# A change to a kernel

A Trainium2 kernel in raw Bass. Each change is traced through the code before it is run; then its result is given, and at the end why.

## The inputs

From the reference program:

~~~python
kernel_name = 'mk_lm_tower_d2_tok_ids1024_r4_e3ac26'
~~~

The reference program's inputs, by name, type and shape:

~~~text
x: int32 [2, 1024]
L0_tok_emb_table: float32 [64, 179]
L0_tok_proj_w: float32 [77, 2112]
L0_tok_proj_b: float32 [77]
L0_tok_window: float32 [64]
L0_attn_gamma: float32 [256]
L0_attn_beta: float32 [256]
L0_attn_f_in_w: float32 [1024, 256]
L0_attn_f_conv_w: float32 [512, 1, 4]
L0_attn_f_conv_b: float32 [512]
L0_attn_f_xproj_w: float32 [48, 512]
L0_attn_f_dt_w: float32 [512, 16]
L0_attn_f_dt_b: float32 [512]
L0_attn_f_A_log: float32 [512, 16]
L0_attn_f_D: float32 [512]
L0_attn_f_out_w: float32 [256, 512]
L0_attn_b_in_w: float32 [1024, 256]
L0_attn_b_conv_w: float32 [512, 1, 4]
L0_attn_b_conv_b: float32 [512]
L0_attn_b_xproj_w: float32 [48, 512]
L0_attn_b_dt_w: float32 [512, 16]
L0_attn_b_dt_b: float32 [512]
L0_attn_b_A_log: float32 [512, 16]
L0_attn_b_D: float32 [512]
L0_attn_b_out_w: float32 [256, 512]
L0_ffn_W: float32 [256, 256]
L0_ffn_b: float32 [256]
L0_ffn_lora_down: float32 [4, 100]
L0_ffn_lora_up: float32 [50, 4]
L0_ffn_down_aux: float32 [100, 256]
L0_ffn_up_aux: float32 [256, 50]
L1_attn_wq: float32 [256, 256]
L1_attn_wk: float32 [256, 256]
L1_attn_wv: float32 [256, 256]
L1_ffn_w1: float32 [1024, 256]
L1_ffn_b1: float32 [1024]
L1_ffn_w2: float32 [256, 1024]
L1_ffn_b2: float32 [256]
~~~

## The kernel

This version passes the check below. Parts that the changes do not touch are left out, as marked.

~~~python
from contextlib import ExitStack
import concourse.bass as bass
from concourse import mybir
ALU = mybir.AluOpType
ACT = mybir.ActivationFunctionType
F32 = mybir.dt.float32
I32 = mybir.dt.int32
F16 = mybir.dt.float16
FP8 = mybir.dt.float8e4
AX_X = mybir.AxisListType.X
P = 128
BATCH, SEQ = 2, 1024
TOK = BATCH * SEQ
TILES = TOK // P
DM = 256
KD = DM // P
VOCAB = 64
NFFT = 64
FREQ = NFFT // 2 + 1
FRAMES = 1 + SEQ // NFFT
NFR = BATCH * FRAMES
EMB = int(DM * 0.7)
ENC = DM - EMB
DI = 2 * DM
MI = DI // P
NST = 16
RANK = 16
CHUNK = 512
# ... lines 29 to 34 stand in the diff
RING = UNR
AHEAD = 2
BANK = 512
FR_BANK = BANK // (2 * FREQ)
FR_BANKS = -(-NFR // FR_BANK)
LOW = RANK + 2 * NST
BIAS_ROW, ZERO_ROW = 64, 96
# ... lines 42 to 49 left out
CHUNKS = [(b, d, h) for b in range(BATCH) for d, h in ((0, 0), (0, 1), (1, 1), (1, 0))]
NCH = len(CHUNKS)
# ... lines 52 to 55 left out
def tower(nc, x, out, stop_after=None):
    g = x.__getitem__
    ctx = ExitStack()
    with ctx:
        def sb(name, shape, dt=F32, where=ctx):
            return where.enter_context(nc.sbuf_tensor(name, shape, dt))
        def sem(name):
# ... lines 63 to 72 stand in the diff
        bank = [psum[:, i, :] for i in range(8)]
        mamba = ExitStack()
        normT = sb("normT", [P, KD, TOK], where=mamba)
        in_w = sb("in_w", [P, 2, KD, 2 * DI], where=mamba)
        out_w = sb("out_w", [P, 2, MI, DM], where=mamba)
        xp_w = sb("xp_w", [P, 2, MI, LOW], where=mamba)
        row_w = sb("row_w", [ZERO_ROW + 1, 2, DI], where=mamba)
        low = sb("low", [BIAS_ROW + 1, STEP], where=mamba)
        conv_w = sb("conv_w", [P, 2, MI, 4], where=mamba)
        a_neg = sb("a_neg", [P, 2, NST, MI], where=mamba)
# ... lines 83 to 88 stand in the diff
        vocab_row = sb("vocab_row", [NFFT, VOCAB], I32, where=front)
        vocab_col = sb("vocab_col", [VOCAB, 1], where=front)
        dft = sb("dft", [NFFT, 2 * FREQ], where=front)
        dft_win = sb("dft_win", [NFFT, 2 * FREQ], where=front)
        window = sb("window", [NFFT, 1], where=front)
        frame_hot = sb("frame_hot", [NFFT, NFR, VOCAB], where=front)
        squares = sb("squares", [VOCAB, NFR, 2 * FREQ], where=front)
        mag = sb("mag", [VOCAB, NFR, FREQ], where=front)
        proj_w = sb("proj_w", [VOCAB, FREQ, ENC], where=front)
# ... lines 98 to 109 stand in the diff
        dtu_s = sb("dtu_s", [P, 2, MI, CHUNK], where=mamba)
        u_pre = sb("u_pre", [P, MI, CHUNK + 4], where=mamba)
        state = sb("state", [P, UNR, MI, CHUNK], where=mamba)
        b_bc = sb("b_bc", [P, 2, CHUNK], where=mamba)
        c_bc = sb("c_bc", [P, 2, CHUNK], where=mamba)
        carry = sb("carry", [P, NST, MI], where=mamba)
        gated = sb("gated", [P, MI, CHUNK], where=mamba)
        bc_dram = nc.dram_tensor("bc_scratch", [2, 2 * NST, CHUNK], F32, kind="Internal").ap()
        mamba.close()
        tail = ctx.enter_context(ExitStack())
        w1 = sb("w1", [P, KD, HID], where=tail)
        cos = sb("cos", [P, SEQ], where=tail)
        sin = sb("sin", [P, SEQ], where=tail)
        wq = sb("wq", [P, KD, DM], where=tail)
        wk = sb("wk", [P, KD, DM], where=tail)
        wv = sb("wv", [P, KD, DM], where=tail)
        lin_w = sb("lin_w", [P, KD, DM], where=tail)
# ... lines 127 to 144 left out
        xT = sb("xT", [P, 2, KD, CHUNK], where=tail)
        rope = sb("rope", [P, 2, 4, CHUNK], where=tail)
        qT = sb("qT", [P, BATCH, KD, SEQ], where=tail)
        kT = sb("kT", [P, BATCH, KD, SEQ], where=tail)
# ... lines 149 to 151 left out
        peak = sb("peak", [P, 2], where=tail)
        neg_peak = sb("neg_peak", [P, 2], where=tail)
        total = sb("total", [P, 2], where=tail)
        inv_total = sb("inv_total", [P, 2], where=tail)
# ... lines 156 to 161 stand in the diff
        spectrum_ready = sem("spectrum_ready")
        squared = sem("squared")
        power_ready = sem("power_ready")
        mag_ready = sem("mag_ready")
        enc_ready = sem("enc_ready")
        enc_copied = sem("enc_copied")
        hot_ready = sem("hot_ready")
        interp_ready = sem("interp_ready")
        embedded = sem("embedded")
        embed_used = sem("embed_used")
        norm_step = sem("norm_step")
        std_ready = sem("std_ready")
        eps_ready = sem("eps_ready")
        norm1_ready = sem("norm1_ready")
        norm_ready = sem("norm_ready")
        transposed = sem("transposed")
        norm_copied = sem("norm_copied")
        weights_ready = sem("weights_ready")
        a_exp = sem("a_exp")
        diag_ready = sem("diag_ready")
# ... lines 182 to 185 left out
        conv_done = sem("conv_done")
        z_tanh = sem("z_tanh")
        u_tanh = sem("u_tanh")
        z_gated = sem("z_gated")
        u_gated = sem("u_gated")
        x_projected = sem("x_projected")
        low_copied = sem("low_copied")
        bc_stored = sem("bc_stored")
        dt_projected = sem("dt_projected")
        dt_soft = sem("dt_soft")
        dt_ready = sem("dt_ready")
# ... lines 197 to 200 left out
        drive_ready = sem("drive_ready")
        scanned = sem("scanned")
        carried = sem("carried")
        weighted_ready = sem("weighted_ready")
        reduced = sem("reduced")
# ... lines 206 to 236 left out
        attended = sem("attended")
        attn_added = sem("attn_added")
        hid_done = sem("hid_done")
        hid_ready = sem("hid_ready")
# ... lines 241 to 250 stand in the diff
        def chunk_start(c):
            b, _, h = CHUNKS[c]
            return b * SEQ + h * CHUNK
        def step_at(c, j):
# ... lines 255 to 260 stand in the diff
            return sum(-(-key_banks(x) // 4) for x in range(a))
        def xt_users(eng, r):
            kind, g = ROUNDS[r]
            if kind == "lin":
                eng.wait_ge(lin_done, 2 * (g + 1))
            elif kind == "qkv":
                eng.wait_ge(v_done, 2 * (g + 1))
            else:
                eng.wait_ge(hid_done, MH * (g + 1))
        def attns_before(r):
            at_ = PLAN.index(ROUNDS[r])
            return QT * sum(1 for s in PLAN[:at_] if s[0] == "attn")
        block = ctx.enter_context(nc.Block())
# ... lines 274 to 281 stand in the diff
                sp.dma_start(dst, src).then_inc(front_loaded, 16)
            sp.dma_start(ident[:, :], g("ident")).then_inc(mamba_loaded, 16)
            sp.dma_start(affine[:, 0, :], g("gamma")).then_inc(mamba_loaded, 16)
            sp.dma_start(affine[:, 1, :], g("beta")).then_inc(mamba_loaded, 16)
            for d, n in enumerate("fb"):
                sp.dma_start(in_w[:, d, :, :], g(n + "_in_w").rearrange("(k p) n -> p k n", p=P)).then_inc(mamba_loaded, 16)
                sp.dma_start(conv_w[:, d, :, :], g(n + "_conv_w").rearrange("(m p) k -> p m k", p=P)).then_inc(mamba_loaded, 16)
                sp.dma_start(row_w[BIAS_ROW:BIAS_ROW + 1, d, :], g(n + "_conv_b")).then_inc(mamba_loaded, 16)
                sp.dma_start(xp_w[:, d, :, :], g(n + "_xproj_w").rearrange("(m p) n -> p m n", p=P)).then_inc(mamba_loaded, 16)
                sp.dma_start(row_w[0:LOW + 1, d, :], g(n + "_dt_w")).then_inc(mamba_loaded, 16)
                sp.dma_start(a_neg[:, d, :, :], g(n + "_A_log").rearrange("p (n m) -> p n m", m=MI)).then_inc(mamba_loaded, 16)
                sp.dma_start(d_skip[:, d, :], g(n + "_D")).then_inc(mamba_loaded, 16)
                sp.dma_start(out_w[:, d, :, :], g(n + "_out_w").rearrange("(m p) n -> p m n", p=P)).then_inc(mamba_loaded, 16)
            def load_state(c, j, q):
                n = UNR * j + q
                for i, (dst, loaded, used) in enumerate(((b_bc, b_loaded, drive_ready),
                                                         (c_bc, c_loaded, weighted_ready))):
                    sp.wait_ge(used, NST * c + n - 2 + 1 + AHEAD)
# ... lines 300 to 302 left out
            for c in range(NCH):
                sp.wait_ge(bc_stored, 16 * STEPS * (c + 1) + ONE)
# ... lines 305 to 309 left out
            sp.wait_ge(z_projected, STEPS * NCH)
            for dst, src in ((up_aux[:, :], g("up_aux")), (down_aux[:, :], g("down_aux")),
# ... lines 312 to 320 left out
                sp.dma_start(dst, src).then_inc(tail_early, 16)
            sp.wait_ge(resid_added, 2 * NCH)
            sp.dma_start(mask[:, :], g("mask")).then_inc(tail_late, 16)
            sp.dma_start(w2[:, :, :], g("w2").rearrange("(m p) n -> p m n", p=P)).then_inc(tail_late, 16)
            o = out.rearrange("(t p) d -> p t d", p=P)
            for h in range(TILES // 2):
                sp.wait_ge(mlp_added, h + 1)
                sp.dma_start(o[:, 2 * h:2 * h + 2, :], resid[:, 2 * h:2 * h + 2, :]).then_inc(stored, 16)
# ... lines 329 to 343 stand in the diff
                pool.wait_ge(u_gated, STEPS * c + j + 1 + ONE)
                pool.tensor_tensor(dtu_s[:, s, :, at(off, STEP)], dt_s[:, s, :, at(off, STEP)],
                                   u_s[:, s, :, at(off, STEP)], ALU.mult).then_inc(dtu_ready, 1)
            def drive(c, j, q):
                n = NST * c + UNR * j + q
                pool.wait_ge(b_loaded[q % 2], 16 * ((NST * c + q) // 2 + 1 + (UNR // 2) * j))
                pool.wait_ge(reduced, n - UNR + 1 + RING)
                pool.tensor_tensor(state[:, q, :, :], dtu_s[:, slot_of(c), :, :],
                                   b_bc[:, q % 2, :].unsqueeze(1).to_broadcast([P, MI, CHUNK]),
                                   ALU.mult).then_inc(drive_ready, 1)
# ... lines 354 to 362 left out
            for c in range(NCH):
                pool.wait_ge(dtu_ready, STEPS * (c + 1))
# ... lines 365 to 373 left out
            for r, (kind, g_) in enumerate(ROUNDS):
                if kind == "lin":
                    pool.wait_ge(tail_norm, 4 * (r + 1))
                    for t in range(4 * g_, 4 * g_ + 4):
                        pool.tensor_tensor(resid[:, t, :], resid[:, t, :], lin_b[:, :],
                                           ALU.add).then_inc(bias_added, 1)
                if kind == "lin" and g_ == 3:
                    pool.tensor_copy(w2_q[:, :, :], w2[:, :, :], saturate=False).then_inc(quantised, 1)
                if kind == "qkv":
                    b, at_ = g_ // 2, (g_ % 2) * CHUNK
                    for w, dst in enumerate((qT, kT)):
                        pool.wait_ge(rope_mul, 8 * g_ + 4 * (w + 1))
                        pool.tensor_tensor(dst[:, b, 0, at_:at_ + CHUNK], rope[:, w, 0, :], rope[:, w, 1, :],
                                           ALU.add).then_inc(rope_add, 1)
                        pool.tensor_tensor(dst[:, b, 1, at_:at_ + CHUNK], rope[:, w, 2, :], rope[:, w, 3, :],
                                           ALU.subtract).then_inc(rope_add, 1)
        @block.tensor
        def _(pe):
            pe.wait_ge(frame_ready, 2)
            for f in range(NFR):
                k, r = divmod(f, FR_BANK)
                mm = pe.matmul(bank[k][0:VOCAB, 2 * FREQ * r:2 * FREQ * (r + 1)], frame_hot[:, f, :],
                               dft_win[:, :], start=True, stop=True)
# ... lines 397 to 425 stand in the diff
                for m in range(MI):
                    for k in range(KD):
                        mm = pe.matmul(dst[:, m * STEP:(m + 1) * STEP],
                                       in_w[:, d, k, first + m * P:first + (m + 1) * P],
                                       normT[:, k, at(tok, STEP)], start=(k == 0), stop=(k == KD - 1))
                return mm
            def project_u(c, j):
                pe.wait_ge(low_copied, STEPS * c + j + ONE)
                project(c, j, U_BANK, 0).then_inc(u_projected, 1)
            def project_z(c, j):
                pe.wait_ge(dt_ready, STEPS * c + j + ONE)
                project(c, j, Z_BANK, DI).then_inc(z_projected, 1)
            def convolve(c, j):
                s, d = STEPS * c + j, CHUNKS[c][1]
                pe.wait_ge(u_copied, s + 1)
                off = step_at(c, j)
                for m in range(MI):
                    pe.matmul(U_BANK[:, m * STEP:(m + 1) * STEP], row_w[BIAS_ROW:BIAS_ROW + 1, d, m * P:(m + 1) * P],
                              low[BIAS_ROW:BIAS_ROW + 1, :],
                              start=True, stop=False)
                    for k in range(4):
                        shift = k if d == 0 else 3 - k
                        mm = pe.matmul(U_BANK[:, m * STEP:(m + 1) * STEP], diag[:, m, k, :],
                                       u_pre[:, m, at(off + shift, STEP)], start=False, stop=(k == 3))
                mm.then_inc(conv_done, 1)
            def x_project(c, j):
                s, d = STEPS * c + j, CHUNKS[c][1]
                pe.wait_ge(u_gated, s + 1 + ONE)
                for m in range(MI):
                    mm = pe.matmul(U_BANK[0:LOW, 0:STEP], xp_w[:, d, m, :],
                                   u_s[:, slot_of(c), m, at(step_at(c, j), STEP)],
                                   start=(m == 0), stop=(m == MI - 1))
                mm.then_inc(x_projected, 1)
            def dt_project(c, j):
                s, d = STEPS * c + j, CHUNKS[c][1]
                pe.wait_ge(low_copied, s + 1 + ONE)
                pe.wait_ge(z_gated, s + 1 + ONE)
                for m in range(MI):
                    mm = pe.matmul(Z_BANK[:, m * STEP:(m + 1) * STEP], row_w[0:LOW + 1, d, m * P:(m + 1) * P],
                                   low[0:LOW + 1, :], start=True, stop=True)
                mm.then_inc(dt_projected, 1)
            def reduce_state(c, j, q):
                pe.wait_ge(weighted_ready, NST * c + UNR * j + q + 1 + AHEAD)
                for m in range(MI):
                    mm = pe.matmul(bank[m][:, :], ident[:, :], state[:, q, m, :],
                                   start=False, stop=False, skip_group_check=True)
                mm.then_inc(reduced, 1)
            def out_project(c):
                d = CHUNKS[c][1]
                pe.wait_ge(y_gated, MI * (c + 1))
                for w, dst in enumerate(bank[0:2]):
                    for r in range(2):
                        t = 2 * w + r
                        for m in range(MI):
# ... lines 480 to 495 stand in the diff
                    pe.matmul(bank[m][:, :], zero_row[:, 0:P], zero_row[:, 0:BANK], start=True, stop=False,
                              skip_group_check=True)
            def ahead(c, j, last):
                return (c + 2, 0) if last else (c + 1, j + 1)
            def body(c, j, first=False, last=False):
# ... lines 501 to 507 left out
                if more:
                    x_project(c + 1, j)
                reduce_state(c, j, 1)
                if more:
                    dt_project(c + 1, j)
# ... lines 513 to 517 left out
                if nc_ < NCH:
                    if last:
                        pe.wait_ge(diag_ready, nc_ // CHUNKS_PER_SEQ + 1)
# ... lines 521 to 544 left out
            for k in range(KD):
                mm = pe.matmul(bank[4][:, k * DM:(k + 1) * DM], lora2[:, k * P:(k + 1) * P], up_aux[:, :],
                               start=True, stop=True)
            mm.then_inc(lora_done, 1)
            def transpose_norm(r):
# ... lines 550 to 553 left out
                for k in range(KD):
                    for t in range(4):
                        mm = pe.transpose(bank[k][:, t * P:(t + 1) * P], norm4[:, t, k * P:(k + 1) * P], ident[:, :])
                    mm.then_inc(xt_transposed, 1)
            def token_major(dsts, x_, w_, n, done, halves=range(2)):
                for h in halves:
                    for t in range(2):
                        for k in range(n):
                            mm = pe.matmul(dsts[h][:, t * DM:(t + 1) * DM],
# ... lines 563 to 565 left out
            def attend_scores(a):
# ... lines 567 to 570 left out
                for c0 in range(0, keys, BANK):
                    n = min(BANK, keys - c0)
                    for k in range(KD):
                        mm = pe.matmul(bank[2 * (a % 2) + c0 // BANK][:, 0:n], qT[:, b, k, i * P:(i + 1) * P],
                                       kT[:, b, k, c0:c0 + n], start=(k == 0), stop=(k == KD - 1))
                mm.then_inc(scores_done, 1)
            def attend_values(a):
# ... lines 578 to 580 left out
                for h in range(-(-n // 4)):
# ... lines 582 to 584 left out
                    for t in range(4 * h, min(4 * h + 4, n)):
                        mm = pe.transpose(bank[4 + past % 2][:, (t % 4) * P:(t % 4 + 1) * P],
# ... lines 587 to 593 left out
                for t in range(n):
                    mm = pe.matmul(bank[6 + a % 2][:, 0:DM], probsT[:, a % 2, t, :], v[:, b, t, :],
# ... lines 596 to 599 left out
            for kind, g_ in PLAN:
# ... lines 601 to 614 left out
                if kind == "qkv":
# ... lines 616 to 622 left out
                    for w, weight in enumerate((wq, wk)):
                        for m in range(KD):
                            for k in range(KD):
                                mm = pe.matmul(bank[4 + 2 * w + m], weight[:, k, m * P:(m + 1) * P], x_[:, k, :],
# ... lines 627 to 640 left out
                if kind == "mlp":
# ... lines 642 to 644 left out
                    for m in range(MH):
# ... lines 646 to 650 left out
                        for k in range(KD):
                            mm = pe.matmul(bank[2 + n % 4], w1[:, k, m * P:(m + 1) * P], x_[:, k, :],
                                           start=(k == 0), stop=(k == KD - 1))
                        mm.then_inc(hid_done, 1)
# ... lines 655 to 659 left out
        def _(act):
            for k in range(FR_BANKS):
                n = min(FR_BANK, NFR - k * FR_BANK)
                act.wait_ge(spectrum_ready, k + 1)
                act.activation(squares[:, k * FR_BANK:k * FR_BANK + n, :],
                               bank[k][0:VOCAB, 0:n * 2 * FREQ].rearrange("p (f c) -> p f c", c=2 * FREQ),
# ... lines 666 to 693 stand in the diff
                    act.wait_ge(conv_done, STEPS * c)
                    act.wait_ge(u_copied, STEPS * c)
                new = u_pre[:, :, 0:3] if d == 0 else u_pre[:, :, CHUNK:CHUNK + 3]
                old = u_pre[:, :, CHUNK:CHUNK + 3] if d == 0 else u_pre[:, :, 0:3]
                act.copy(new, zeros[:, :, :] if opens_pass(c) else old).then_inc(edge_ready, 1)
            def copy_u(c, j):
                s, d = STEPS * c + j, CHUNKS[c][1]
                act.wait_ge(u_projected, s + 1)
                act.copy(u_pre[:, :, at(step_at(c, j) + (3 if d == 0 else 0), STEP)],
                         U_BANK[:, :].rearrange("p (m t) -> p m t", m=MI)).then_inc(u_copied, 1)
            def tanh_z(c, j):
                act.wait_ge(z_projected, STEPS * c + j + 1)
                act.activation(z_s[:, slot_of(c), :, at(step_at(c, j), STEP)],
                               Z_BANK[:, :].rearrange("p (m t) -> p m t", m=MI), ACT.Tanh).then_inc(z_tanh, 1)
            def tanh_u(c, j):
                act.wait_ge(conv_done, STEPS * c + j + 1)
                act.activation(u_s[:, slot_of(c), :, at(step_at(c, j), STEP)],
                               U_BANK[:, :].rearrange("p (m t) -> p m t", m=MI), ACT.Tanh).then_inc(u_tanh, 1)
            def store_step(c, j):
                act.wait_ge(low_copied, STEPS * c + j + 1 + ONE)
                act.dma_start(bc_dram[slot_of(c), :, at(step_at(c, j), STEP)],
                             low[RANK:LOW, :]).then_inc(bc_stored, 16)
            def exp_dt(c, j):
                s = STEPS * c + j
                dst = dt_s[:, slot_of(c), :, at(step_at(c, j), STEP)]
                act.wait_ge(dt_projected, s + 1 + ONE)
                act.activation(dst, Z_BANK[:, :].rearrange("p (m t) -> p m t", m=MI), ACT.Abs).then_inc(dt_soft, 1)
                act.wait_ge(dt_soft, 3 * s + 1)
                act.sem_inc(wait_carrier, 1)
                act.activation(dst, dst, ACT.Exp, scale=-1.0).then_inc(dt_soft, 1)
            def log_dt(c, j):
                s = STEPS * c + j
                dst = dt_s[:, slot_of(c), :, at(step_at(c, j), STEP)]
                act.wait_ge(dt_soft, 3 * s + 2)
                act.sem_inc(wait_carrier, 1)
                act.activation(dst, dst, ACT.Ln, bias=1.0).then_inc(dt_soft, 1)
            def decays(c, j, q):
                n = UNR * j + q
                d = CHUNKS[c][1]
                for m in range(MI):
                    act.wait_ge(scanned, MI * (NST * c + n) + m - 1 + AHEAD)
                    act.activation(decay[m % 2], dt_s[:, slot_of(c), m, :], ACT.Exp,
# ... lines 736 to 748 stand in the diff
                if more:
                    if first:
                        act.wait_ge(y_gated, MI * c)
                    tanh_u(c + 1, j)
                decays(c, j, 1)
                if more:
                    tanh_z(c + 1, j)
                decays(c, j, 2)
                if more:
                    store_step(c + 1, j)
                decays(c, j, 3)
                if more:
                    exp_dt(c + 1, j)
                if last:
                    if c + 2 < NCH:
                        open_edge(c + 2)
                        copy_u(c + 2, 0)
# ... lines 766 to 771 left out
            for c in range(NCH):
                act.wait_ge(dt_ready, STEPS * (c + 1) + ONE)
# ... lines 774 to 815 left out
            for kind, g_ in PLAN:
# ... lines 817 to 837 left out
                if kind == "mlp":
                    for m in range(MH):
# ... lines 840 to 842 left out
                        act.wait_ge(hid_done, n + 1)
                        if m == 0 and g_ >= 2:
                            act.wait_ge(mlp_done, 2 * (g_ - 1))
                        act.activation(hid_q[:, g_ % 2, m, :], bank[2 + n % 4], ACT.Relu, bias=b1[:, m:m + 1],
# ... lines 847 to 853 stand in the diff
            dve.tensor_scalar(dft_win[:, :], dft[:, :], window[:, 0:1], None, ALU.mult).then_inc(frame_ready, 1)
# ... lines 855 to 912 stand in the diff
                dve.wait_ge(z_tanh, STEPS * c + j + 1)
                z = z_s[:, slot_of(c), :, at(step_at(c, j), STEP)]
                dve.scalar_tensor_tensor(out=z, in0=z, scalar=1.0, in1=psum_step(Z_BANK), op0=ALU.add,
                                         op1=ALU.mult).then_inc(z_gated, 1)
            def gate_u(c, j):
                dve.wait_ge(u_tanh, STEPS * c + j + 1)
                u = u_s[:, slot_of(c), :, at(step_at(c, j), STEP)]
                dve.scalar_tensor_tensor(out=u, in0=u, scalar=1.0, in1=psum_step(U_BANK), op0=ALU.add,
                                         op1=ALU.mult).then_inc(u_gated, 1)
            def copy_low(c, j):
                s = STEPS * c + j
                dve.wait_ge(x_projected, s + 1)
                dve.wait_ge(dt_projected, s + ONE)
                dve.wait_ge(bc_stored, 16 * s + ONE)
                dve.tensor_copy(low[0:LOW, :], U_BANK[0:LOW, 0:STEP]).then_inc(low_copied, 1)
            def finish_dt(c, j):
                s = STEPS * c + j
                dve.wait_ge(dt_soft, 3 * s + 3)
                dt = dt_s[:, slot_of(c), :, at(step_at(c, j), STEP)]
                dve.scalar_tensor_tensor(out=dt, in0=psum_step(Z_BANK), scalar=0.0, in1=dt, op0=ALU.max,
                                         op1=ALU.add).then_inc(dt_ready, 1)
            def scan(c, j, q):
                n = UNR * j + q
                back = CHUNKS[c][1] == 1
                dve.wait_ge(drive_ready, NST * c + n + 1 + AHEAD)
                for m in range(MI):
# ... lines 939 to 943 left out
                    dve.tensor_tensor_scan(h, a, h, start, ALU.mult, ALU.add).then_inc(scanned, 1)
                dve.wait_ge(scanned, MI * (NST * c + n + 1) + AHEAD)
# ... lines 946 to 952 left out
                dve.tensor_tensor(state[:, q, :, :], state[:, q, :, :],
                                  c_bc[:, q % 2, :].unsqueeze(1).to_broadcast([P, MI, CHUNK]),
                                  ALU.mult).then_inc(weighted_ready, 1)
            def take_y(c):
                s, d = slot_of(c), CHUNKS[c][1]
                dve.wait_ge(reduced, NST * (c + 1) + RING)
                if c > 0:
                    dve.wait_ge(out_projected, 2 * c)
                for m in range(MI):
                    dve.scalar_tensor_tensor(out=gated[:, m, :], in0=u_s[:, s, m, :], scalar=d_skip[:, d, m:m + 1],
                                             in1=bank[m][:, :], op0=ALU.mult, op1=ALU.add).then_inc(y_ready, 1)
                for m in range(MI):
                    dve.wait_ge(y_ready, MI * c + m + 1)
                    dve.tensor_tensor(gated[:, m, :], gated[:, m, :], z_s[:, s, m, :], ALU.mult).then_inc(y_gated, 1)
            def add_out(c):
                for w, src in enumerate(bank[0:2]):
                    dve.wait_ge(out_projected, 2 * c + w + 1)
                    if c + w > 0:
# ... lines 971 to 980 stand in the diff
                more = c + 1 < NCH
                if first and c > 0:
                    take_y(c - 1)
                scan(c, j, 0)
                if first and c > 0:
                    add_out(c - 1)
                if more:
                    gate_u(c + 1, j)
                scan(c, j, 1)
                if more:
# ... lines 991 to 997 stand in the diff
                    finish_dt(c + 1, j)
            for c in range(NCH):
                dve.wait_ge(weighted_ready, NST * c + AHEAD)
                body(c, 0, first=True)
                with dve.Fori(1, STEPS - 1) as j:
                    body(c, j)
                body(c, STEPS - 1, last=True)
# ... lines 1005 to 1007 left out
            def tail_normalise(r):
# ... lines 1009 to 1013 left out
                for t in range(4):
                    dve.bn_stats(stats4[:, t, :], resid[:, 4 * g_ + t, :]).then_inc(tail_stats, 1)
# ... lines 1016 to 1092 left out
def constants():
# ... lines 1094 to 1097 left out
    dft = np.concatenate([np.cos(turn), np.sin(turn)], 1).astype(np.float32)
# ... lines 1099 to 1102 left out
    interp = np.zeros((NFR + 1, TOK), np.float32)
# ... lines 1104 to 1106 left out
    interp[NFR] = 1.0
# ... lines 1108 to 1118 left out
def layout(a):
# ... lines 1120 to 1124 left out
    at = np.arange(FRAMES)[:, None] * NFFT + np.arange(NFFT)[None, :]
# ... lines 1126 to 1174 left out
~~~

## The check

Each version is built for the chip and then run in the instruction-level simulator with its race detector on. The run must end, and the outputs must be finite and agree with the reference within bounds. A version can fail by a data race, a semaphore race, a deadlock, NaN or inf, wrong values, a read of memory that it has not written, or a refusal by the build. The simulator fills memory that was never written with NaN and refuses most reads of bytes that still belong to an earlier tile.

## Change 1, to the kernel above

~~~diff
--- before.py
+++ after.py
@@ -29,6 +29,8 @@
 CHUNKS_PER_SEQ = SEQ // CHUNK
 STEP = 128
 STEPS = CHUNK // STEP
+GRP = 4
+GROUPS = TILES // GRP
 UNR = 4
 EPS = 1e-5
 ONE = 1
@@ -63,10 +65,10 @@
             return ctx.enter_context(nc.semaphore(name))
         resid = sb("resid", [P, TILES, DM])
         ident = sb("ident", [P, P])
-        stats = sb("stats", [P, 2, 6])
-        meanvar = sb("meanvar", [P, 2, 2])
-        std = sb("std", [P, 2])
-        rstd = sb("rstd", [P, 2])
+        stats = sb("stats", [P, GRP, 6])
+        meanvar = sb("meanvar", [P, GRP, 2])
+        std = sb("std", [P, GRP])
+        rstd = sb("rstd", [P, GRP])
         eps = sb("eps", [P, 1])
         credits = sb("credits", [1, 16])
         psum = ctx.enter_context(nc.psum_tensor("psum", [P, 8, BANK], F32))
@@ -83,6 +85,7 @@
         d_skip = sb("d_skip", [P, 2, MI], where=mamba)
         affine = sb("affine", [P, 2, KD], where=mamba)
         zeros = sb("zeros", [P, MI, 3], where=mamba)
+        diag = sb("diag", [P, MI, 4, P], where=mamba)
         front = ExitStack()
         ids = sb("ids", [VOCAB, TOK], I32, where=front)
         frame_ids = sb("frame_ids", [NFFT, NFR], I32, where=front)
@@ -98,12 +101,11 @@
         table = sb("table", [VOCAB, EMB], where=front)
         interp = sb("interp", [NFR + 1, TOK], where=front)
         enc = sb("enc", [NFR + 1, ENC], where=front)
-        tile_hot = sb("tile_hot", [VOCAB, 2, P], where=front)
-        interp_tile = sb("interp_tile", [NFR + 1, 2, P], where=front)
-        norm1 = sb("norm1", [P, 2, DM], where=front)
-        norm2 = sb("norm2", [P, 2, DM], where=front)
+        group_hot = sb("group_hot", [VOCAB, GRP, P], where=front)
+        interp_group = sb("interp_group", [NFR + 1, GRP, P], where=front)
+        norm1 = sb("norm1", [P, GRP, DM], where=front)
+        norm2 = sb("norm2", [P, GRP, DM], where=front)
         front.close()
-        diag = sb("diag", [P, MI, 4, P], where=mamba)
         u_s = sb("u_s", [P, 2, MI, CHUNK], where=mamba)
         z_s = sb("z_s", [P, 2, MI, CHUNK], where=mamba)
         dt_s = sb("dt_s", [P, 2, MI, CHUNK], where=mamba)
@@ -156,6 +158,7 @@
         hid_q = sb("hid_q", [P, 2, MH, CHUNK], FP8, where=tail)
         mlp_q = sb("mlp_q", [P, 2, 2 * DM], F16, where=tail)
         wait_carrier = sem("wait_carrier")
+        frames_loaded = sem("frames_loaded")
         front_loaded = sem("front_loaded")
         mamba_loaded = sem("mamba_loaded")
         frame_ready = sem("frame_ready")
@@ -241,10 +244,11 @@
         mlp_done = sem("mlp_done")
         mlp_rounded = sem("mlp_rounded")
         mlp_added = sem("mlp_added")
-        FRONT_LOADS = 10
+        FRAME_LOADS, FRONT_LOADS = 4, 6
         EARLY_LOADS, LATE_LOADS = 14, 2
         MAMBA_LOADS = 3 + 2 * 8
-        WEIGHT_STEPS = 2 + 4
+        NORM_STEPS = 2 * GRP + 1
+        WEIGHT_STEPS = 4 + 2
         zero_row = row_w[ZERO_ROW:ZERO_ROW + 1, 0, :].bitcast(mybir.dt.bfloat16)
         U_BANK, Z_BANK = bank[4], bank[5]
         decay = bank[6:8]
@@ -255,6 +259,15 @@
             return j * STEP if CHUNKS[c][1] == 0 else j * -STEP + (STEPS - 1) * STEP
         def at(off, n):
             return bass.ds(off, n)
+        def build_diag(eng, c):
+            d = CHUNKS[c][1]
+            if c > 0:
+                eng.wait_ge(conv_done, STEPS * c)
+            for m in range(MI):
+                for k in range(4):
+                    ins = eng.tensor_scalar(diag[:, m, k, :], ident[:, :], conv_w[:, d, m, k:k + 1], 0.5,
+                                            ALU.mult, ALU.mult)
+            ins.then_inc(diag_ready, 1)
         def key_banks(a):
             return a % QT + 1
         def copies_before(a):
@@ -274,8 +287,9 @@
         @block.sync
         def _(sp):
             for dst, src in ((frame_ids[:, :], g("frame_ids")), (vocab_row[:, :], g("vocab_row")),
-                             (dft[:, :], g("dft")), (window[:, :], g("window")),
-                             (proj_w[:, :, :], g("proj_w")), (enc[NFR:NFR + 1, :], g("proj_b")),
+                             (dft[:, :], g("dft")), (window[:, :], g("window"))):
+                sp.dma_start(dst, src).then_inc(frames_loaded, 16)
+            for dst, src in ((proj_w[:, :, :], g("proj_w")), (enc[NFR:NFR + 1, :], g("proj_b")),
                              (ids[:, :], g("ids").to_broadcast([VOCAB, TOK])),
                              (vocab_col[:, :], g("vocab_col")),
                              (table[:, :], g("table")), (interp[:, :], g("interp"))):
@@ -329,15 +343,21 @@
             sp.wait_ge(stored, 16 * (TILES // 2))
         @block.gpsimd
         def _(pool):
-            for i, credit in enumerate((embedded, embed_used, transposed, norm_copied,
-                                        scanned, weighted_ready, drive_ready)):
+            for i, credit in enumerate((scanned, weighted_ready, drive_ready)):
                 pool.memset(credits[:, i:i + 1], 0.0).then_inc(credit, AHEAD)
-            pool.memset(credits[:, 7:8], 0.0).then_inc(reduced, RING)
-            for i, credit in enumerate((low_copied, z_gated, u_gated, dt_ready, dt_projected, bc_stored)):
-                pool.memset(credits[:, 8 + i:9 + i], 0.0).then_inc(credit, ONE)
+            pool.memset(credits[:, 3:4], 0.0).then_inc(reduced, RING)
+            for i, credit in enumerate((transposed, norm_copied, low_copied, z_gated, u_gated, dt_ready,
+                                        dt_projected, bc_stored)):
+                pool.memset(credits[:, 4 + i:5 + i], 0.0).then_inc(credit, ONE)
             pool.memset(eps[:, :], EPS).then_inc(eps_ready, 1)
             pool.memset(low[:, :], 1.0).then_inc(weights_ready, 1)
             pool.memset(zeros[:, :, :], 0.0).then_inc(weights_ready, 1)
+            pool.wait_ge(mamba_loaded, 16 * MAMBA_LOADS)
+            build_diag(pool, 0)
+            pool.tensor_scalar(in_w[:, :, :, DI:2 * DI], in_w[:, :, :, DI:2 * DI], 0.5, None,
+                               ALU.mult).then_inc(weights_ready, 1)
+            pool.wait_ge(a_exp, 1)
+            pool.tensor_scalar(a_neg[:, :, :, :], a_neg[:, :, :, :], -1.0, None, ALU.mult).then_inc(weights_ready, 1)
             def make_dtu(c, j):
                 s, off = slot_of(c), step_at(c, j)
                 pool.wait_ge(dt_ready, STEPS * c + j + 1 + ONE)
@@ -397,29 +417,34 @@
                 if r == FR_BANK - 1 or f == NFR - 1:
                     mm.then_inc(spectrum_ready, 1)
             pe.wait_ge(mag_ready, 1)
+            pe.wait_ge(front_loaded, 16 * FRONT_LOADS)
             for f in range(FREQ):
                 mm = pe.matmul(bank[5][0:NFR, 0:ENC], mag[:, :, f], proj_w[:, f, :],
                                start=(f == 0), stop=(f == FREQ - 1))
             mm.then_inc(enc_ready, 1)
             pe.wait_ge(enc_copied, 1)
             pe.wait_ge(mamba_loaded, 16 * MAMBA_LOADS)
-            with pe.Fori(0, TILES // 2) as i:
-                for p in range(2):
-                    t = 2 * i + p
-                    pe.wait_ge(hot_ready, t + 1)
-                    pe.wait_ge(interp_ready, t + 1)
-                    pe.wait_ge(embed_used, t - 1 + AHEAD)
-                    pe.matmul(bank[p][:, 0:EMB], tile_hot[:, p, :], table[:, :], start=True, stop=True)
-                    pe.matmul(bank[p][:, EMB:DM], interp_tile[:, p, :], enc[:, :],
-                              start=True, stop=True).then_inc(embedded, 1)
-                for p in range(2):
-                    t = 2 * i + p
-                    pe.wait_ge(norm_ready, t + 1)
-                    pe.wait_ge(norm_copied, t - 1 + AHEAD)
+            def embed(i):
+                pe.wait_ge(hot_ready, i + 1)
+                pe.wait_ge(interp_ready, i + 1)
+                for p in range(GRP):
+                    pe.matmul(bank[p][:, 0:EMB], group_hot[:, p, :], table[:, :], start=True, stop=True)
+                    mm = pe.matmul(bank[p][:, EMB:DM], interp_group[:, p, :], enc[:, :], start=True, stop=True)
+                mm.then_inc(embedded, 1)
+            def transpose_group(i):
+                pe.wait_ge(norm_copied, i + ONE)
+                for p in range(GRP):
+                    pe.wait_ge(norm_ready, GRP * i + p + 1)
                     for k in range(KD):
-                        mm = pe.transpose(bank[2 + p][:, k * P:(k + 1) * P], norm2[:, p, k * P:(k + 1) * P],
+                        mm = pe.transpose(bank[4 + p][:, k * P:(k + 1) * P], norm2[:, p, k * P:(k + 1) * P],
                                           ident[:, :])
-                    mm.then_inc(transposed, 1)
+                mm.then_inc(transposed, 1)
+            embed(0)
+            with pe.Fori(0, GROUPS - 1) as i:
+                pe.wait_ge(embed_used, i + 1)
+                embed(i + 1)
+                transpose_group(i)
+            transpose_group(GROUPS - 1)
             def project(c, j, dst, first):
                 d = CHUNKS[c][1]
                 tok = chunk_start(c) + step_at(c, j)
@@ -480,16 +505,20 @@
                             mm = pe.matmul(dst[:, r * DM:(r + 1) * DM], gated[:, m, t * P:(t + 1) * P],
                                            out_w[:, d, m, :], start=(m == 0), stop=(m == MI - 1))
                     mm.then_inc(out_projected, 1)
-            pe.wait_ge(norm_copied, TILES + AHEAD)
+            def project_step(c, j):
+                convolve(c, j)
+                project_z(c, j)
+                x_project(c, j)
+                dt_project(c, j)
+            pe.wait_ge(norm_copied, GROUPS + ONE)
             pe.wait_ge(weights_ready, WEIGHT_STEPS)
             pe.wait_ge(diag_ready, 1)
             pe.wait_ge(edge_ready, 1)
-            with pe.Fori(0, STEPS) as j:
-                project_u(0, j)
-                project_z(0, j)
-                convolve(0, j)
-                x_project(0, j)
-                dt_project(0, j)
+            project_u(0, 0)
+            with pe.Fori(0, STEPS - 1) as j:
+                project_step(0, j)
+                project_u(0, j + 1)
+            project_step(0, STEPS - 1)
             def open_sums(c):
                 pe.wait_ge(resid_added, 2 * c)
                 for m in range(MI):
@@ -666,28 +695,33 @@
                                ACT.Square).then_inc(squared, 1)
             act.wait_ge(power_ready, 1)
             act.activation(mag[:, :, :], mag[:, :, :], ACT.Sqrt).then_inc(mag_ready, 1)
+            act.wait_ge(front_loaded, 16 * FRONT_LOADS)
+            def cut_interp(i):
+                act.copy(interp_group[:, :, :], interp[:, at(i * GRP * P, GRP * P)].rearrange("p (t n) -> p t n", t=GRP)
+                         ).then_inc(interp_ready, 1)
+            cut_interp(0)
             act.wait_ge(mamba_loaded, 16 * MAMBA_LOADS)
-            act.wait_ge(front_loaded, 16 * FRONT_LOADS)
+            act.activation(a_neg[:, :, :, :], a_neg[:, :, :, :], ACT.Exp).then_inc(a_exp, 1)
             act.wait_ge(eps_ready, 1)
             def deviation(round_):
-                act.wait_ge(norm_step, 5 * round_ + 4)
+                act.wait_ge(norm_step, NORM_STEPS * round_ + 2 * GRP)
                 act.activation(std[:, :], meanvar[:, :, 1], ACT.Sqrt, bias=eps[:, 0:1]).then_inc(std_ready, 1)
-            with act.Fori(0, TILES // 2) as i:
-                for p in range(2):
-                    t = 2 * i + p
-                    act.wait_ge(embedded, t - 1 + AHEAD)
-                    act.copy(interp_tile[:, p, :], interp[:, at(t * P, P)]).then_inc(interp_ready, 1)
+            def copy_group(i):
+                act.wait_ge(transposed, i + 1 + ONE)
+                for k in range(KD):
+                    ins = act.activation(normT[:, k, at(i * GRP * P, GRP * P)].rearrange("p (t n) -> p t n", t=GRP),
+                                         psum[:, 4:8, k * P:(k + 1) * P],
+                                         ACT.Identity, scale=affine[:, 0, k:k + 1], bias=affine[:, 1, k:k + 1])
+                ins.then_inc(norm_copied, 1)
+            with act.Fori(0, GROUPS - 1) as i:
                 deviation(2 * i)
+                act.wait_ge(embedded, i + 1)
+                cut_interp(i + 1)
                 deviation(2 * i + 1)
-                for p in range(2):
-                    t = 2 * i + p
-                    act.wait_ge(transposed, t + 1 + AHEAD)
-                    for k in range(KD):
-                        ins = act.activation(normT[:, k, at(t * P, P)], bank[2 + p][:, k * P:(k + 1) * P],
-                                             ACT.Identity, scale=affine[:, 0, k:k + 1],
-                                             bias=affine[:, 1, k:k + 1])
-                    ins.then_inc(norm_copied, 1)
-            act.activation(a_neg[:, :, :, :], a_neg[:, :, :, :], ACT.Exp).then_inc(a_exp, 1)
+                copy_group(i)
+            deviation(2 * GROUPS - 2)
+            deviation(2 * GROUPS - 1)
+            copy_group(GROUPS - 1)
             def open_edge(c):
                 d = CHUNKS[c][1]
                 if c > 0:
@@ -736,13 +770,18 @@
                                    scale=a_neg[:, d, at(n, 1), m]).then_inc(decay_ready, 1)
             act.wait_ge(weights_ready, WEIGHT_STEPS)
             open_edge(0)
-            with act.Fori(0, STEPS) as j:
-                copy_u(0, j)
-                tanh_z(0, j)
-                tanh_u(0, j)
-                store_step(0, j)
-                exp_dt(0, j)
+            def start_step(c, j):
+                tanh_u(c, j)
+                tanh_z(c, j)
+                store_step(c, j)
+                exp_dt(c, j)
+            copy_u(0, 0)
+            with act.Fori(0, STEPS - 1) as j:
+                start_step(0, j)
+                copy_u(0, j + 1)
                 log_dt(0, j)
+            start_step(0, STEPS - 1)
+            log_dt(0, STEPS - 1)
             def body(c, j, first=False, last=False):
                 more = c + 1 < NCH
                 decays(c, j, 0)
@@ -847,7 +886,7 @@
                                        saturate=False).then_inc(hid_ready, 1)
         @block.vector
         def _(dve):
-            dve.wait_ge(front_loaded, 16 * FRONT_LOADS)
+            dve.wait_ge(frames_loaded, 16 * FRAME_LOADS)
             dve.tensor_tensor(frame_hot[:, :, :], frame_ids[:, :].unsqueeze(2).to_broadcast([NFFT, NFR, VOCAB]),
                               vocab_row[:, :].unsqueeze(1).to_broadcast([NFFT, NFR, VOCAB]),
                               ALU.is_equal).then_inc(frame_ready, 1)
@@ -855,58 +894,49 @@
             dve.wait_ge(squared, FR_BANKS)
             dve.tensor_tensor(mag[:, :, :], squares[:, :, 0:FREQ], squares[:, :, FREQ:2 * FREQ],
                               ALU.add).then_inc(power_ready, 1)
+            def find_hot(i):
+                dve.tensor_scalar(group_hot[:, :, :], ids[:, at(i * GRP * P, GRP * P)].rearrange("p (t n) -> p t n", t=GRP),
+                                  vocab_col[:, 0:1], None, ALU.is_equal).then_inc(hot_ready, 1)
+            dve.wait_ge(front_loaded, 16 * FRONT_LOADS)
+            find_hot(0)
+            dve.wait_ge(mamba_loaded, 16 * MAMBA_LOADS)
+            dve.memset(row_w[ZERO_ROW:ZERO_ROW + 1, :, :], 0.0).then_inc(weights_ready, 1)
+            conv_b = row_w[BIAS_ROW:BIAS_ROW + 1, :, :]
+            dve.tensor_scalar(conv_b, conv_b, 0.5, None, ALU.mult).then_inc(weights_ready, 1)
             dve.wait_ge(enc_ready, 1)
             dve.tensor_copy(enc[0:NFR, :], bank[5][0:NFR, 0:ENC]).then_inc(enc_copied, 1)
             def normalise(src, dst, round_, done):
-                base = 5 * round_
-                for p in range(2):
+                base = NORM_STEPS * round_
+                for p in range(GRP):
                     dve.bn_stats(stats[:, p, :], src[p]).then_inc(norm_step, 1)
-                for p in range(2):
+                for p in range(GRP):
                     dve.wait_ge(norm_step, base + (p + 1))
                     dve.sem_inc(wait_carrier, 1)
                     dve.bn_aggr(meanvar[:, p, :], stats[:, p, :]).then_inc(norm_step, 1)
                 dve.wait_ge(std_ready, round_ + 1)
                 dve.reciprocal(rstd[:, :], std[:, :]).then_inc(norm_step, 1)
-                dve.wait_ge(norm_step, base + 5)
-                for p in range(2):
+                dve.wait_ge(norm_step, base + NORM_STEPS)
+                for p in range(GRP):
                     dve.tensor_scalar(dst[p], src[p], meanvar[:, p, 0:1], rstd[:, p:p + 1], ALU.subtract,
                                       ALU.mult).then_inc(done, 1)
             def tiles_of(t, n):
                 return resid[:, at(t, n), :].rearrange("p t d -> p (t d)")
-            with dve.Fori(0, TILES // 2) as i:
-                for p in range(2):
-                    t = 2 * i + p
-                    dve.wait_ge(embedded, t - 1 + AHEAD)
-                    dve.tensor_scalar(tile_hot[:, p, :], ids[:, at(t * P, P)], vocab_col[:, 0:1], None,
-                                      ALU.is_equal).then_inc(hot_ready, 1)
-                dve.wait_ge(embedded, 2 * i + 2 + AHEAD)
-                normalise([bank[p][:, 0:DM] for p in range(2)], [norm1[:, p, :] for p in range(2)], 2 * i,
+            def norm_group(i):
+                normalise([bank[p][:, 0:DM] for p in range(GRP)], [norm1[:, p, :] for p in range(GRP)], 2 * i,
                           norm1_ready)
-                for p in range(2):
-                    dve.wait_ge(norm1_ready, 2 * i + p + 1)
-                    dve.tensor_tensor(tiles_of(2 * i + p, 1), bank[p][:, 0:DM], norm1[:, p, :],
-                                      ALU.add).then_inc(embed_used, 1)
-                dve.wait_ge(transposed, 2 * i + AHEAD)
-                normalise([norm1[:, p, :] for p in range(2)], [norm2[:, p, :] for p in range(2)], 2 * i + 1,
+                dve.wait_ge(norm1_ready, GRP * (i + 1))
+                dve.tensor_tensor(resid[:, at(i * GRP, GRP), :], psum[:, 0:GRP, 0:DM], norm1[:, :, :],
+                                  ALU.add).then_inc(embed_used, 1)
+                dve.wait_ge(transposed, i + ONE)
+                normalise([norm1[:, p, :] for p in range(GRP)], [norm2[:, p, :] for p in range(GRP)], 2 * i + 1,
                           norm_ready)
-            dve.wait_ge(mamba_loaded, 16 * MAMBA_LOADS)
-            dve.tensor_scalar(in_w[:, :, :, DI:2 * DI], in_w[:, :, :, DI:2 * DI], 0.5, None,
-                              ALU.mult).then_inc(weights_ready, 1)
-            dve.memset(row_w[ZERO_ROW:ZERO_ROW + 1, :, :], 0.0).then_inc(weights_ready, 1)
-            conv_b = row_w[BIAS_ROW:BIAS_ROW + 1, :, :]
-            dve.tensor_scalar(conv_b, conv_b, 0.5, None, ALU.mult).then_inc(weights_ready, 1)
-            dve.wait_ge(a_exp, 1)
-            dve.tensor_scalar(a_neg[:, :, :, :], a_neg[:, :, :, :], -1.0, None, ALU.mult).then_inc(weights_ready, 1)
-            dve.wait_ge(transposed, TILES + AHEAD)
-            def build_diag(c):
-                d = CHUNKS[c][1]
-                if c > 0:
-                    dve.wait_ge(conv_done, STEPS * c)
-                for m in range(MI):
-                    for k in range(4):
-                        ins = dve.tensor_scalar(diag[:, m, k, :], ident[:, :], conv_w[:, d, m, k:k + 1], 0.5,
-                                                ALU.mult, ALU.mult)
-                ins.then_inc(diag_ready, 1)
+            with dve.Fori(0, GROUPS - 1) as i:
+                dve.wait_ge(embedded, i + 1)
+                find_hot(i + 1)
+                norm_group(i)
+            dve.wait_ge(embedded, GROUPS)
+            norm_group(GROUPS - 1)
+            dve.wait_ge(transposed, GROUPS + ONE)
             def psum_step(b):
                 return b[:, :].rearrange("p (m t) -> p m t", m=MI)
             def gate_z(c, j):
@@ -971,10 +1001,9 @@
                         dve.wait_ge(resid_added, 2 * c + w)
                     r = tiles_of(chunk_start(c) // P + 2 * w, 2)
                     dve.tensor_tensor(r, r, src[:, :], ALU.add).then_inc(resid_added, 1)
-            build_diag(0)
             with dve.Fori(0, STEPS) as j:
+                gate_u(0, j)
                 gate_z(0, j)
-                gate_u(0, j)
                 copy_low(0, j)
                 finish_dt(0, j)
             def body(c, j, first=False, last=False):
@@ -991,7 +1020,7 @@
                     copy_low(c + 1, j)
                     gate_z(c + 1, j)
                 if last and c + 2 < NCH and opens_pass(c + 2):
-                    build_diag(c + 2)
+                    build_diag(dve, c + 2)
                 scan(c, j, 2)
                 scan(c, j, 3)
                 if more:
~~~

### Trace

1. The hunks in order.
 - Constants: `GRP = 4`, `GROUPS = 4`.
 - `stats`, `meanvar`, `std` and `rstd` widen from 2 to `GRP`.
 - `diag` moves ahead of `front`.
 - `front` gets `group_hot`, `interp_group` and wider `norm1`, `norm2`.
 - New semaphore `frames_loaded`. The loads split 4 + 6, `NORM_STEPS = 9`, `WEIGHT_STEPS = 4 + 2`.
 - `build_diag(eng, c)` becomes shared.
 - Pool: the credits are reassigned; it takes `build_diag(pool, 0)`, the `in_w` scale and the `a_neg` negate.
 - PE: `embed`/`transpose_group` over banks 0-3 and 4-7, and a reordered first-chunk projection.
 - Act: early `a_exp`, `cut_interp`, `copy_group`, reordered prologue.
 - DVE: `find_hot`, `norm_group`, row scaling earlier, `gate_u` before `gate_z`, `build_diag(dve, c + 2)`.

2. Space and aliasing. `stats` grows 48 bytes, `meanvar` 16, `std` and `rstd` 8 each: 80 bytes. `diag` followed `front.close()` before, so it already sat at the end of `zeros`; it keeps that relative address, and so do `u_s` and everything after it. The overlay of `tail` on `mamba` is therefore unchanged. The printed persistent and mamba buffers sum to about 196,300 bytes, below the roughly 208 KiB usable by the Trainium skill's SBUF page. `front` now starts where `u_s` starts and totals about 62,960 bytes (`ids` 8192, `frame_hot` 8704, `squares` 8976, `mag` 4488, `proj_w` 10164, `interp` 8192, two groups 4096, two norms 8192, and small ones). `u_s`, `z_s`, `dt_s` and `dtu_s` cover 65,536, so `u_pre` lies beyond `front`.

3. Can a late buffer overwrite a live `front` buffer? `u_s` is first written by `tanh_u(0, 0)`, after `conv_done`. PE reached that after `norm_copied >= 5`, so all four groups were embedded, normalised, transposed and copied. `dtu_s` is written by Pool after `dt_ready` and `u_gated`, later still. The early Pool write is `diag`, which shares no bytes with `front` now. That is precisely the access that the move of the allocation protects.

4. Loads. `frames_loaded` counts `frame_ids`, `vocab_row`, `dft`, `window`: four, 64. `front_loaded` counts `proj_w`, `proj_b`, `ids`, `vocab_col`, `table`, `interp`: six, 96. DVE's frame work reads only the first set. PE waits for 96 before `proj_w`, Act before `interp`, DVE before `ids`. Each wait is for a full total, so partial DMA counts cannot meet it.

5. Weights. Pool increments `weights_ready` for `low`, `zeros`, `in_w`, `a_neg`; DVE for the zero row and `conv_b`. Total 6, and both PE and Act wait for 6. Is `a_neg` negated before its exp? `pool.wait_ge(a_exp, 1)` precedes it, and Act's exp follows `mamba_loaded`. Act's exp needs only the `mag` chain and loads, so Pool is not part of a cycle; `eps` and all credits are issued by Pool before its first wait.

6. `build_diag` on Pool reads `ident` and `conv_w` after `mamba_loaded`; every operand is SBUF fp32, with one pointer scalar and one immediate. Only its last instruction increments. Each Q7 core is in order on its own partitions and completion needs all eight, so that increment covers the earlier sixteenths. The later DVE build waits `conv_done >= STEPS * (c + 2)`, which PE reaches only after using the earlier diag, so the second writer and the second increment are ordered.

7. Credits. `transposed` and `norm_copied` start at 1; `embedded` and `embed_used` start at 0. Slots 0-2, 3 and 4-11 fit `credits[1, 16]`. Every printed use of these four semaphores is rewritten.

8. Group loop, first trip. `embed(0)` waits `hot_ready >= 1`, `interp_ready >= 1`, both made before the loops. It writes banks 0-3; Act's spectrum reads finished before `mag_ready`, which PE waited for. DVE waits `embedded >= 1`, writes `group_hot` for group 1, does four stats and four aggregates. Act waits `norm_step >= 8`, gives `std_ready = 1`; the reciprocal makes 9. After four `norm1_ready`, one add reads banks 0-3 and writes `resid[0:4]`, then `embed_used = 1`. `transposed >= 1` is met by the credit. Round 1 needs `norm_step >= 17`, which is 9 + 8. PE meanwhile runs `embed(1)` after `embed_used >= 1`, then transposes into banks 4-7.

9. Middle trip i = 1. Act passed `copy_group(0)` at `transposed >= 2`. DVE rewrites `norm2` after `transposed >= 2`, so PE has read the old contents. PE transposes after `norm_copied >= 2`, so Act has emptied banks 4-7. `interp_group` for group 2 is written after `embedded >= 2`. Last: `embed(3)` comes in PE trip 2 and `find_hot(3)` in DVE trip 2; the peeled tails give `transposed = 5`, `norm_copied = 5`, matching `GROUPS + ONE`.

10. Can an early or late credit let a wait pass by the wrong increment? `transposed`'s credit precedes `norm_copied`'s on Pool, and PE needs the latter before its first transpose, so Act's `>= 2` needs the real transpose.

11. Statistics reuse. Act overwrites `std` in round r + 1 only at `9(r+1) + 8`, past the reciprocal that read it. DVE overwrites `meanvar` after `std_ready`, past Act's read. Normalisation waits `base + 9`.

12. PSUM shapes. The add has one PSUM input `[128, 4, 256]` across banks 0-3; the Trainium skill's advanced page allows one instruction to read several banks. Act reads `psum[:, 4:8, ...]` as `[128, 4, 128]` into matching `normT`. PE's concurrent writes are on the other four banks. Two `start=True` groups per embed bank use disjoint columns and each completes at once.

13. First-chunk prologue. PE issues u(0), then conv(j), z(j), x(j), dt(j), u(j+1). u(j+1) waits `low_copied >= j + 2`, so `copy_low(j)` has read U_BANK. z(j+1) waits `dt_ready >= j + 2`. Could Act's `copy_u(j+1)` before `log_dt(j)` close a cycle? It needs only `u_projected >= j + 2`, which needs `low_copied` from DVE, already ahead of `finish_dt(j)`. Then `log_dt` releases `finish_dt`, then z(j+1). No cycle. `copy_u(j+1)` writes `u_pre` from off + 131 while conv(j) reads up to off + 130.

14. `gate_u` first matches PE's convolve-before-z and Act's `tanh_u`-before-`tanh_z`; `x_project` waits `u_gated`, `dt_project` waits `z_gated`. At j = 3 totals end at STEPS as before. The main loop's omitted lines see the same counts.

15. Forecast: no fault was found. The riskiest new access is Pool's early write of `diag` during the front phase; `diag = sb(...)` ahead of `front = ExitStack()` closes it, with `diag_ready` ordering the readers. Residual doubt is over builder handling of the new dynamic rearranged slices.

Verdict before the run: it passes the check (chance of passing: 86 in 100).

### Result

The version passed the check.

## Why change 1 passed

A near version failed with a data race:

~~~text
RaceCondition: Single-core race (core 0)
READ(proj_w) without proper synchronization with prior op WRITE(proj_w) that updates front_loaded to 16, but this READ only waited on front_loaded >= 0. The prior op is SDMA packets on HWDGE queue of SP (qSPDynamicHW) engines 0,1,2,3,4,5,6,7,8,9,10,11,12,13,14,15 (#4 on engine 0).
Prior Instruction I-56 :  SP DMACopy out=[dt.float32@proj_w_set:[[2541, 64], [1, 2541]]] in=[dt.float32@in_proj_w_set:[[2541, 64], [1, 2541]]] queue=qSPDynamicHW mode=Copy oob_is_err=True cce_op=AluOpType.bypass single_packet=False ant_dge_precooked=False  update:S[front_loaded]+=16
[cut]
~~~

From that version to this one:

~~~diff
--- before.py
+++ after.py
@@ -418,4 +418,5 @@
                     mm.then_inc(spectrum_ready, 1)
             pe.wait_ge(mag_ready, 1)
+            pe.wait_ge(front_loaded, 16 * FRONT_LOADS)
             for f in range(FREQ):
                 mm = pe.matmul(bank[5][0:NFR, 0:ENC], mag[:, :, f], proj_w[:, f, :],
~~~

The near version breaks at the split of the loads. `proj_w` is the first load that counts on `front_loaded`, while DVE's opening wait becomes `dve.wait_ge(frames_loaded, 16 * FRAME_LOADS)`. That total of 64 covers `frame_ids`, `vocab_row`, `dft` and `window` only.

In the earlier kernel DVE waited for all ten loads first, so the chain through `frame_ready`, the spectrum and `mag_ready` also told PE that `proj_w` had landed. After the split, `pe.wait_ge(mag_ready, 1)` says nothing about it. The line that keeps the read right is `pe.wait_ge(front_loaded, 16 * FRONT_LOADS)`, a wait for 96, the sum of all six loads.

The near version lacks exactly that line. Its message names `READ(proj_w)` against the SP load that updates `front_loaded` to 16, with the read having waited only on `front_loaded >= 0`. The printed part of the message does not name the reading instruction; it is likely the first `mag[:, :, f], proj_w[:, f, :]` matmul. The front waits of Act and DVE do not help, since nothing makes PE's matmul follow them.

The rule is in the message and in the Trainium skill's DMA page: a load's data has landed only once its full semaphore count has arrived.

The trace in hindsight. The forecast was right. Step 4 decided it: it recounts the split as 64 and 96 and finds "PE waits for 96 before `proj_w`", the very wait whose absence fails in the near version. It does not say that `mag_ready` used to carry that order. Step 15 put the largest risk on Pool's early `diag` write; step 3 closes that access, by the moved allocation.



Step 14 rests partly on left-out lines of the main loop, which it says itself. The pass settles step 15's doubt over the dynamic rearranged slices for the build and the simulator; it settles nothing about a chip.

To carry over. When a change splits one load semaphore in two so that an engine can start earlier, check every reader of the later loads that was ordered only through that engine's old wait, and find its own wait for the full count or a chain from an engine that has waited for it.
